# GroupNorm, 3x3 convolution with bias, and residual addition over 32 images

A Trainium2 kernel in raw Bass, and a series of changes to it. Each change is traced through the code, then its result is given.

The kernel takes the images in pairs with channels on partitions: tiles A and B hold the first 128 channels of the two images, and tile R holds the last 64 channels of both. Each pair runs in four row steps, and each step and tile is one unit, numbered 3 * k + t. The scalar engine normalises rows into norm, the vector engine forms the six-point row transform v, which is split into fp16 high and low parts, and the tensor engine multiplies them into three PSUM banks of one of two bank sets. The scalar engine drains bank 0 and the vector engine banks 1 and 2; the vector engine then forms four output rows per tile, adds them to xt, and the sync queue stores them. Counting semaphores order the engines, with m13_ready, halves and finished credited by FREE = 2 so that two units may be in PSUM, while the next pair's group statistics are computed between the units.

## The reference

~~~python
import numpy as np
import jax
import jax.numpy as jnp
def _softmax(x, axis=-1):
    return jax.nn.softmax(x, axis=axis)
def _gelu(x):
    return jax.nn.gelu(x, approximate=True)
def _silu(x):
    return jax.nn.silu(x)
def _sigmoid(x):
    return jax.nn.sigmoid(x)
def _layernorm(x, axis=-1, eps=1e-5):
    m = jnp.mean(x, axis=axis, keepdims=True)
    v = jnp.var(x, axis=axis, keepdims=True)
    return (x - m) / jnp.sqrt(v + eps)
def _scatter_add(tgt, idx, src, axis=0):
    return tgt.at[idx].add(src)
def _segment_sum(src, seg, n):
    return jax.ops.segment_sum(src, seg, n)
kernel_name = 'mk_conv_preact_d1_conv_nchw192_834165'
def setup_inputs(seed: int = 0):
    np.random.seed(seed)
    _w = jnp.asarray
    def _rec_inputs():
        import jax
        import jax.numpy as jnp
        _gk = jax.random.key(seed)
        x = -0.000357 + 1 * jax.random.normal(jax.random.fold_in(_gk, 1), (32, 192, 56, 56), jnp.float32)
        return x
    x = _rec_inputs()
    def _L0_conv_setup():
        import jax, jax.numpy as jnp
        import numpy as np
        B, CIN, H, W = (32, 192, 56, 56)
        COUT, K, PAD, STRIDE = (192, 3, 1, 1)
        key = jax.random.key(seed)
        k1, k2 = jax.random.split(key, 2)
        x = jax.random.normal(k1, (B, CIN, H, W), dtype=jnp.float32)
        weight = jax.random.normal(k2, (COUT, CIN * K * K), dtype=jnp.float32) * 0.02
        bias = jnp.zeros((COUT,), dtype=jnp.float32)
        return {'x': x, 'weight': weight, 'bias': bias}
    _L0_conv_all = _L0_conv_setup()
    _L0_conv_in = {k: v for k, v in _L0_conv_all.items() if k in ('weight', 'bias', )}
    del _L0_conv_all
    return {
        "x": x,
        "L0_conv_weight": _L0_conv_in["weight"],
        "L0_conv_bias": _L0_conv_in["bias"],
    }
def reference(x, L0_conv_weight, L0_conv_bias):
    import jax
    import jax.numpy as jnp
    def _L0_conv_ref(x, weight, bias):
        import jax, jax.numpy as jnp
        import numpy as np
        B, CIN, H, W = (32, 192, 56, 56)
        COUT, K, PAD, STRIDE = (192, 3, 1, 1)
        xp = jnp.pad(x, ((0, 0), (0, 0), (PAD, PAD), (PAD, PAD)))
        Bn, C, Hp, Wp = xp.shape
        Ho = (Hp - K) // STRIDE + 1
        Wo = (Wp - K) // STRIDE + 1
        patches = jnp.stack([xp[:, :, i:i + Ho * STRIDE:STRIDE, j:j + Wo * STRIDE:STRIDE] for i in range(K) for j in range(K)], axis=2)
        cols = patches.reshape(Bn, C * K * K, Ho * Wo)
        out = jnp.einsum('bkl,ok->bol', cols, weight) + bias[None, :, None]
        return out.reshape(Bn, COUT, Ho, Wo)
    def _gn(v, G=32, eps=1e-5):
        B_, C_, H_, W_ = v.shape
        g = v.reshape(B_, G, C_ // G, H_, W_)
        m = jnp.mean(g, axis=(2, 3, 4), keepdims=True)
        s = jnp.var(g, axis=(2, 3, 4), keepdims=True)
        return ((g - m) / jnp.sqrt(s + eps)).reshape(v.shape)
    def _ln_c(v, eps=1e-6):
        m = jnp.mean(v, axis=1, keepdims=True)
        s = jnp.var(v, axis=1, keepdims=True)
        return (v - m) / jnp.sqrt(s + eps)
    def _ln_t(v, eps=1e-5):
        m = jnp.mean(v, axis=-1, keepdims=True)
        s = jnp.var(v, axis=-1, keepdims=True)
        return (v - m) / jnp.sqrt(s + eps)
    def _to_tokens(v):
        B_, C_, H_, W_ = v.shape
        return v.reshape(B_, C_, H_ * W_).transpose(0, 2, 1)
    def _from_tokens(t, like):
        B_, C_, H_, W_ = like.shape
        return t.transpose(0, 2, 1).reshape(B_, C_, H_, W_)
    x = x + _L0_conv_ref(_gn(x), L0_conv_weight, L0_conv_bias)
    return x
_drawn_inputs = setup_inputs
def setup_inputs(seed=0):
    import zlib
    import numpy as np
    out = dict(_drawn_inputs(seed))
    spreads = {'L0_conv_bias': (0.0, 0.1)}
    factors = {}
    for name, (base, spread) in spreads.items():
        noise = np.random.default_rng([zlib.crc32(name.encode()), seed]).standard_normal(out[name].shape)
        drawn = base * np.exp(spread * noise) if base else spread * noise
        out[name] = jnp.asarray(drawn.astype(out[name].dtype))
    for name, factor in factors.items():
        out[name] = (out[name] * factor).astype(out[name].dtype)
    return out
~~~

## The kernel

This version passes the check below.

~~~python
from contextlib import ExitStack
import numpy as np
import concourse.bass as bass
from concourse import mybir
F32 = mybir.dt.float32
F16 = mybir.dt.float16
BF16 = mybir.dt.bfloat16
I32 = mybir.dt.int32
ALU = mybir.AluOpType
ACT = mybir.ActivationFunctionType
AX = mybir.AxisListType
P = 128
IMAGES, CH, H, W = 32, 192, 56, 56
REST = CH - P
GROUPS, EPS = 32, 1e-5
PER_GROUP = CH // GROUPS
KX = 3
TAPS = 3 * KX
PAIRS = IMAGES // 2
OUT = 4
POINTS = OUT + 2
TILES = (4, 4, 3, 3)
STEPS = len(TILES)
FIRST_ROW = [OUT * sum(TILES[:j]) for j in range(STEPS)]
MAXT = max(TILES)
WP = W + 2
assert OUT * sum(TILES) == H
SLOT = {1: 0, 3: 1, 2: 2, 4: 3, 0: 4, 5: 5}
BANKS = POINTS // 2
A, B, R = 0, 1, 2
V_SCALE = 32.0
U_SCALE = 2.0 ** 14
LEAST = 2.0 ** -100
EXPONENT = 0x7F800000
PROLOGUE = [(R, 0), (A, 0), (B, 0), (R, 1)]
LEAD = len(PROLOGUE)
def group_matrices():
    a = np.arange(P) // PER_GROUP
    r = (P + np.arange(P) % REST) // PER_GROUP
    image = np.arange(P) // REST
    aa = a[:, None] == a[None]
    ra = r[:, None] == a[None]
    ar = a[:, None] == r[None]
    rr = (r[:, None] == r[None]) & (image[:, None] == image[None])
    mats = [aa, ra & (image[:, None] == 0), ra & (image[:, None] == 1),
            ar & (image[None] == 0), ar & (image[None] == 1), rr]
    return (np.stack(mats, axis=1) / PER_GROUP).astype(np.float32)
AA, RA0, RA1, AR0, AR1, RR = range(6)
def preact_conv(nc, x, w_rows, w_cols, bias, matrices, identity, out):
    with ExitStack() as ctx:
        def sb(name, shape, dt=F32):
            return ctx.enter_context(nc.sbuf_tensor(name, shape, dt))
        def sem(name):
            return ctx.enter_context(nc.semaphore(name))
        xt = sb("xt", [P, 2, 3, H, W])
        norm = sb("norm", [P, 2, OUT * MAXT + 2, W])
        diff = sb("diff", [P, MAXT, OUT, W])
        quad = sb("quad", [P, MAXT, 2, W])
        v = sb("v", [P, MAXT, POINTS, W])
        va = sb("va", [P, 2, 2, 2, MAXT, POINTS, WP], F16)
        vr = sb("vr", [P, 2, MAXT, POINTS, WP], F16)
        st = sb("st", [P, 2, 2, 2, MAXT, POINTS, WP], F16)
        m13 = sb("m13", [P, 2, 2 * MAXT * W])
        sums = sb("sums", [P, 2, 2 * MAXT * W])
        difs = sb("difs", [P, 2, 2 * MAXT * W])
        part = sb("part", [P, MAXT, OUT, W])
        ua = sb("ua", [P, 2, POINTS, KX, CH], F16)
        ur = sb("ur", [P, POINTS, KX, CH], F16)
        ul = sb("ul", [P, POINTS, CH], F16)
        us = sb("us", [P, POINTS, CH], F16)
        mats = sb("mats", [P, 6, P])
        ident = sb("ident", [P, P])
        ones = sb("ones", [P, P])
        biases = sb("biases", [P, 2])
        unscale = sb("unscale", [P, 2])
        minus = sb("minus", [P, 2])
        scales = sb("scales", [P, 6, 2])
        diag = sb("diag", [P, 2, P])
        row_scale = sb("row_scale", [P, CH])
        unread = sb("unread", [P, H * W], BF16)
        total = sb("total", [P, 3])
        neg_mean = sb("neg_mean", [P, 3])
        squares = sb("squares", [P, 3])
        ch_mean = sb("ch_mean", [P, 3])
        ch_var = sb("ch_var", [P, 3])
        mean = sb("mean", [P, 3])
        dev = sb("dev", [P, 3])
        spread = sb("spread", [P, 3])
        ve = sb("ve", [P, 3])
        sd = sb("sd", [P, 3])
        r0 = sb("r0", [P, 3])
        r1 = sb("r1", [P, 3])
        rstd = sb("rstd", [P, 2, 3])
        shift = sb("shift", [P, 2, 3])
        flat = xt[:, 1, :, :, :].rearrange("p u h w -> p (u h w)")
        WIDE = TAPS * CH
        wr = [flat[:, i * WIDE:(i + 1) * WIDE] for i in (0, 1)]
        wc = [flat[:, i * WIDE:(i + 1) * WIDE].rearrange("p (i k o) -> p i k o", i=3, k=KX)
              for i in (2, 3)]
        FU = POINTS * KX * CH
        assert FU == 2 * WIDE
        u = flat[:, 0:FU].rearrange("p (s k o) -> p s k o", s=POINTS, k=KX)
        low_rest = flat[:, 4 * WIDE:4 * WIDE + FU // 2].bitcast(F16)\
            .rearrange("p (s k o) -> p s k o", s=POINTS, k=KX)
        ps = ctx.enter_context(nc.psum_tensor("ps", [P, 8, 512], F32))
        STAT = 2 * BANKS
        x_loaded = [[sem(f"x_loaded{p}{t}") for t in range(3)] for p in range(2)]
        rows_loaded = sem("rows_loaded")
        cols_loaded = sem("cols_loaded")
        const_loaded = sem("const_loaded")
        cleared = sem("cleared")
        set_dve = sem("set_dve")
        diag_ready = sem("diag_ready")
        spread_out = sem("spread_out")
        weights_ready = sem("weights_ready")
        summed = sem("summed")
        moments_in = sem("moments_in")
        moments_out = sem("moments_out")
        var_ready = sem("var_ready")
        sd_ready = sem("sd_ready")
        stat_dve = sem("stat_dve")
        rstd_ready = sem("rstd_ready")
        sp_passed = sem("sp_passed")
        edged = sem("edged")
        normed = sem("normed")
        diffed = sem("diffed")
        v_ready = sem("v_ready")
        high_ready = sem("high_ready")
        low_ready = [sem(f"low_ready{t}") for t in range(3)]
        stacked = [sem("stacked0"), sem("stacked1")]
        products = sem("products")
        m13_ready = sem("m13_ready")
        halves = sem("halves")
        combined = sem("combined")
        residual = sem("residual")
        finished = sem("finished")
        y_stored = [sem("y_stored0"), sem("y_stored1")]
        STACK_INC = 8 * 16
        UNIT_INC = [16, 16, 32]
        PAIR_STORED = STEPS * sum(UNIT_INC)
        FREE = 2
        CREDIT = 16
        def outside(j):
            return (j == 0) + (j == STEPS - 1)
        def edges_before(j, t):
            order = [(R, 0), (A, 0), (B, 0), (R, 1), (A, 1), (B, 1), (R, 2), (A, 2), (B, 2), (R, 3), (A, 3), (B, 3)]
            return sum(outside(jj) for _, jj in order[:order.index((t, j)) + 1])
        block = ctx.enter_context(nc.Block())
        @block.sync
        def _(sp):
            def load(first, par):
                for t in (A, B):
                    sp.dma_start(xt[:, par, t], x[bass.ds(first + t, 1), 0:P].rearrange("n c h w -> (n c) h w"))\
                      .then_inc(x_loaded[par][t], 16)
                for i in (0, 1):
                    sp.dma_start(xt[i * REST:(i + 1) * REST, par, R],
                                 x[bass.ds(first + i, 1), P:CH].rearrange("n c h w -> (n c) h w"))\
                      .then_inc(x_loaded[par][R], 16)
            def store(first, par, t, j):
                rows = slice(FIRST_ROW[j], FIRST_ROW[j] + OUT * TILES[j])
                if t != R:
                    sp.dma_start(out[bass.ds(first + t, 1), 0:P, rows].rearrange("n c h w -> (n c) h w"),
                                 xt[:, par, t, rows]).then_inc(y_stored[par], 16)
                else:
                    for i in (0, 1):
                        sp.dma_start(out[bass.ds(first + i, 1), P:CH, rows].rearrange("n c h w -> (n c) h w"),
                                     xt[i * REST:(i + 1) * REST, par, t, rows]).then_inc(y_stored[par], 16)
            def stack(j, sp_):
                n = TILES[j] * POINTS * WP
                for i in (0, 1):
                    mine = slice(i * REST, (i + 1) * REST)
                    high = vr[mine, 0].rearrange("p t s c -> p (t s c)")
                    low = vr[mine, 1].rearrange("p t s c -> p (t s c)")
                    s1 = st[:, sp_, i, 0].rearrange("p t s c -> p (t s c)")
                    s2 = st[:, sp_, i, 1].rearrange("p t s c -> p (t s c)")
                    sp.dma_start(s1[0:REST, 0:n], high[:, 0:n]).then_inc(stacked[sp_], 16)
                    sp.dma_start(s1[REST:P, 0:n], low[:, 0:n]).then_inc(stacked[sp_], 16)
                    sp.dma_start(s2[0:REST, 0:n], high[:, 0:n]).then_inc(stacked[sp_], 16)
                    sp.dma_start(s2[REST:P, 0:n - 1], high[:, 1:n]).then_inc(stacked[sp_], 16)
            sp.dma_start(wr[0], w_rows[0:P]).then_inc(rows_loaded, 16)
            for i in (0, 1):
                sp.dma_start(wr[1][i * REST:(i + 1) * REST], w_rows[P:CH]).then_inc(rows_loaded, 16)
            sp.dma_start(mats[:], matrices).then_inc(const_loaded, 16)
            sp.dma_start(ident[:], identity).then_inc(const_loaded, 16)
            sp.dma_start(biases[:, 0:1], bias[0:P]).then_inc(const_loaded, 16)
            for i in (0, 1):
                sp.dma_start(biases[i * REST:(i + 1) * REST, 1:2], bias[P:CH]).then_inc(const_loaded, 16)
            load(0, 0)
            sp.dma_start(wc[0], w_cols[0:P]).then_inc(cols_loaded, 16)
            for i in (0, 1):
                sp.dma_start(wc[1][i * REST:(i + 1) * REST], w_cols[P:CH]).then_inc(cols_loaded, 16)
            for par in (0, 1):
                sp.sem_inc(y_stored[par], CREDIT)
            for k in (0, 1):
                sp.wait_ge(low_ready[R], k + 1)
                stack(k, k % 2)
            sp.wait_ge(weights_ready, 1)
            def body(m, last=False):
                for par in (0, 1):
                    final = last and par == 1
                    first = 4 * m + 2 * par
                    if not final:
                        sp.wait_ge(y_stored[1 - par], PAIR_STORED * (m + par) + CREDIT)
                        sp.sem_inc(sp_passed, 1)
                        load(first + 2, 1 - par)
                    for j in range(STEPS):
                        k = 8 * m + 4 * par + j
                        for t in (A, B, R):
                            sp.wait_ge(finished, 3 * k + t + 1 + FREE)
                            sp.sem_inc(sp_passed, 1)
                            store(first, par, t, j)
                        if not (final and j >= 2):
                            sp.wait_ge(low_ready[R], k + 3)
                            sp.sem_inc(sp_passed, 1)
                            sp.wait_ge(products, 3 * BANKS * (k + 1))
                            stack((j + 2) % STEPS, j % 2)
            with sp.Fori(0, PAIRS // 2 - 1) as m:
                body(m)
            body(PAIRS // 2 - 1, last=True)
            for par in (0, 1):
                sp.wait_ge(y_stored[par], PAIR_STORED * PAIRS // 2 + CREDIT)
        @block.tensor
        def _(pe):
            def average(rnd):
                src = (ch_mean, spread)[rnd]
                terms = [(A, [(AA, A), (RA0, R)]), (B, [(AA, B), (RA1, R)]), (R, [(AR0, A), (AR1, B), (RR, R)])]
                for t, parts in terms:
                    for i, (mat, s) in enumerate(parts):
                        mm = nc.tensor.matmul(ps[:, STAT + rnd, t:t + 1], mats[:, mat], src[:, s:s + 1],
                                              start=(i == 0), stop=(i == len(parts) - 1))
                mm.then_inc(moments_out, 1)
            def bank_of_products(b, g_par, t, j):
                n, kp = TILES[j], j % 2
                images = (t,) if t != R else (0, 1)
                couts = slice(0, P) if t != R else slice(P, CH)
                for s in (2 * b, 2 * b + 1):
                    at_cols = slice((s % 2) * n * W, (s % 2 + 1) * n * W)
                    def parts(i, part, kx):
                        return va[:, kp, i, part, 0:n, s, kx:kx + W]
                    def stacks(i, which, kx):
                        return st[:, kp, i, which, 0:n, s, kx:kx + W]
                    terms = []
                    for kx in range(KX):
                        terms += [(ua[:, 0, s, kx, couts], parts, 0, kx),
                                  (ua[:, 1, s, kx, couts], parts, 0, kx),
                                  (ua[:, 0, s, kx, couts], parts, 1, kx)]
                    terms += [(ur[:, s, kx, couts], stacks, 0, kx) for kx in range(KX)]
                    terms += [(ul[:, s, couts], stacks, 0, KX - 1), (us[:, s, couts], stacks, 1, 0)]
                    for i_term, (lhs, tile_of, which, kx) in enumerate(terms):
                        for i in images:
                            at = slice(0, P) if t != R else slice(i * REST, (i + 1) * REST)
                            mm = nc.tensor.matmul(ps[at, BANKS * g_par + b, at_cols], lhs, tile_of(i, which, kx),
                                                  start=(i_term == 0), stop=(i_term == len(terms) - 1))
                mm.then_inc(products, 1)
            pe.wait_ge(const_loaded, 80)
            pe.wait_ge(cleared, 1)
            pe.wait_ge(diag_ready, 1)
            nc.tensor.matmul(ps[:, 0, 0:P], ones[:], diag[:, 0], start=True, stop=True)
            nc.tensor.matmul(ps[:, 1, 0:REST], ones[0:REST], diag[0:REST, 1, 0:REST], start=True, stop=True)\
              .then_inc(spread_out, 1)
            for rnd in (0, 1):
                pe.wait_ge(moments_in, rnd + 1)
                average(rnd)
            pe.wait_ge(weights_ready, 1)
            def body(n, last=False):
                for j in range(STEPS):
                    k = STEPS * n + j
                    for t in (A, B, R):
                        g_par = (j + t) % 2
                        if t != R:
                            pe.wait_ge(low_ready[t], k + 1)
                        if t == A:
                            pe.wait_ge(stacked[j % 2], STACK_INC * (2 * n + j // 2 + 1))
                        for b in range(BANKS):
                            rnd = {(2, B, 0): 0, (2, R, 0): 1}.get((j, t, b))
                            if rnd is not None and not last:
                                pe.wait_ge(moments_in, 2 * n + 3 + rnd)
                                average(rnd)
                            pe.wait_ge((m13_ready, halves, finished)[b], 3 * k + t + 1)
                            bank_of_products(b, g_par, t, j)
            with pe.Fori(0, PAIRS - 1) as n:
                body(n)
            body(PAIRS - 1, last=True)
        @block.scalar
        def _(act):
            SUM_STEPS = 7
            def x_flat(par, t):
                return xt[:, par, t].rearrange("p h w -> p (h w)")
            def sum_x(p, par, t, m):
                act.wait_ge(x_loaded[par][t], UNIT_INC[t] * (m + 1))
                if not (isinstance(p, int) and p == 0 and t == A):
                    act.wait_ge(summed, SUM_STEPS * p + t)
                nc.scalar.activation(unread[:], x_flat(par, t), ACT.Copy, accum_out=total[:, t:t + 1])\
                  .then_inc(summed, 1)
            def negate_means(p):
                act.wait_ge(summed, SUM_STEPS * p + 3)
                nc.scalar.mul(neg_mean[:], total[:], -1.0 / (H * W)).then_inc(summed, 1)
            def sum_squares(p, par, t):
                act.wait_ge(summed, SUM_STEPS * p + 4 + t)
                nc.scalar.activation(unread[:], x_flat(par, t), ACT.Square, bias=neg_mean[:, t:t + 1],
                                     accum_out=squares[:, t:t + 1]).then_inc(summed, 1)
            def deviation(p):
                act.wait_ge(var_ready, p + 1)
                nc.scalar.activation(sd[:], ve[:], ACT.Sqrt).then_inc(sd_ready, 1)
            def normalise(q_par, t, par, j):
                first, n = FIRST_ROW[j] - 1, OUT * TILES[j] + 2
                top, bottom = max(first, 0), min(first + n, H)
                nc.scalar.activation(norm[:, q_par, top - first:bottom - first], xt[:, par, t, top:bottom],
                                     ACT.Identity, bias=shift[:, par, t:t + 1], scale=rstd[:, par, t:t + 1])\
                  .then_inc(normed, 1)
            def high(q, t, j):
                n = TILES[j]
                act.wait_ge(v_ready, q + 1)
                to = va[:, j % 2, t, 0, 0:n] if t != R else vr[:, 0, 0:n]
                nc.scalar.copy(to[:, :, :, 1:1 + W].rearrange("p t s c -> p (t s) c"),
                               v[:, 0:n].rearrange("p t s c -> p (t s) c")).then_inc(high_ready, 1)
            for t in (A, B, R):
                sum_x(0, 0, t, 0)
            negate_means(0)
            for t in (A, B, R):
                sum_squares(0, 0, t)
            deviation(0)
            act.wait_ge(cleared, 3)
            act.wait_ge(const_loaded, 80)
            act.wait_ge(rstd_ready, 1)
            normalise(0, R, 0, 0)
            following = PROLOGUE[1:] + [(A, 1)]
            for q, (t, k) in enumerate(PROLOGUE):
                if q:
                    act.wait_ge(v_ready, q)
                nt, nk = following[q]
                normalise((q + 1) % 2, nt, 0, nk)
                if (t, k) == (R, 1):
                    act.wait_ge(stacked[0], STACK_INC)
                high(q, t, k)
            def m1_m3(k, j, t):
                n, g_par, c = TILES[j] * W, (j + t) % 2, t // 2
                act.wait_ge(products, BANKS * (3 * k + t) + 1)
                act.wait_ge(halves, 3 * k + t + 1)
                bank = ps[:, BANKS * g_par]
                nc.scalar.activation(m13[:, g_par, 0:n], bank[:, 0:n], ACT.Identity,
                                     bias=biases[:, c:c + 1], scale=unscale[:, c:c + 1])
                nc.scalar.mul(m13[:, g_par, n:2 * n], bank[:, n:2 * n], unscale[:, c:c + 1])\
                  .then_inc(m13_ready, 1)
            act.wait_ge(weights_ready, 1)
            m1_m3(0, 0, A)
            def body(m, last=False):
                for par in (0, 1):
                    final = last and par == 1
                    p, p_par = 2 * m + par + 1, 1 - par
                    for j in range(STEPS):
                        k = 8 * m + 4 * par + j
                        for t in (A, B, R):
                            if (j, t) == (2, B) and not final:
                                deviation(p)
                            ahead = {A: 1, B: 1, R: 2}[t]
                            if not (final and j + ahead >= STEPS):
                                if t == R:
                                    act.wait_ge(stacked[(j + 1) % 2],
                                                STACK_INC * (4 * m + 2 * par + (j + 1) // 2 + 1))
                                high(LEAD + 3 * k + t, t, (j + ahead) % STEPS)
                            if t != R:
                                m1_m3(k, j, t + 1)
                            elif not (final and j == STEPS - 1):
                                m1_m3(k + 1, (j + 1) % STEPS, A)
                            nt, nj = (t + 1) % 3, j + {A: 1, B: 2, R: 2}[t]
                            if (j, t) == (2, B) and not final:
                                act.wait_ge(rstd_ready, p + 1)
                            if not (final and nj >= STEPS):
                                normalise((LEAD + j + t + 1) % 2, nt, (par + nj // STEPS) % 2, nj % STEPS)
                            if final:
                                continue
                            if (j, t) == (0, B):
                                sum_x(p, p_par, A, m + par)
                            if (j, t) == (0, R):
                                sum_x(p, p_par, B, m + par)
                                sum_x(p, p_par, R, m + par)
                            if (j, t) == (1, A):
                                negate_means(p)
                                sum_squares(p, p_par, A)
                            if (j, t) == (1, B):
                                sum_squares(p, p_par, B)
                                sum_squares(p, p_par, R)
            with act.Fori(0, PAIRS // 2 - 1) as m:
                body(m)
            body(PAIRS // 2 - 1, last=True)
        @block.vector
        def _(dve):
            setup_steps = [0]
            def link(ins):
                setup_steps[0] += 1
                ins.then_inc(set_dve, 1)
                dve.wait_ge(set_dve, setup_steps[0])
            CHAIN = 13
            def link_stat(ins, p, i):
                ins.then_inc(stat_dve, 1)
                dve.wait_ge(stat_dve, CHAIN * p + i)
            def channel_moments(p):
                dve.wait_ge(summed, 7 * p + 7)
                link_stat(nc.vector.tensor_scalar(ch_mean[:], neg_mean[:], -1.0, None, ALU.mult), p, 1)
                link_stat(nc.vector.tensor_scalar(ch_var[:], squares[:], 1.0 / (H * W), None, ALU.mult), p, 2)
                dve.sem_inc(moments_in, 1)
            def group_mean(p):
                dve.wait_ge(moments_out, 2 * p + 1)
                link_stat(nc.vector.tensor_copy(mean[:], ps[:, STAT, 0:3]), p, 3)
                link_stat(nc.vector.tensor_tensor(dev[:], ch_mean[:], mean[:], ALU.subtract), p, 4)
                link_stat(nc.vector.tensor_tensor(dev[:], dev[:], dev[:], ALU.mult), p, 5)
                link_stat(nc.vector.tensor_tensor(spread[:], dev[:], ch_var[:], ALU.add), p, 6)
                dve.sem_inc(moments_in, 1)
            def group_var(p):
                dve.wait_ge(moments_out, 2 * p + 2)
                link_stat(nc.vector.tensor_scalar(ve[:], ps[:, STAT + 1, 0:3], EPS, None, ALU.add), p, 7)
                dve.sem_inc(var_ready, 1)
            def group_rstd(p, par):
                dve.wait_ge(sd_ready, p + 1)
                link_stat(nc.vector.reciprocal(r0[:], sd[:]), p, 8)
                link_stat(nc.vector.tensor_tensor(r1[:], ve[:], r0[:], ALU.mult), p, 9)
                link_stat(nc.vector.scalar_tensor_tensor(r1[:], r1[:], -0.5, r0[:], ALU.mult, ALU.mult), p, 10)
                link_stat(nc.vector.tensor_scalar(r1[:], r1[:], V_SCALE, 1.5 * V_SCALE, ALU.mult, ALU.add), p, 11)
                link_stat(nc.vector.tensor_tensor(rstd[:, par], r0[:], r1[:], ALU.mult), p, 12)
                link_stat(nc.vector.scalar_tensor_tensor(shift[:, par], mean[:], -1.0, rstd[:, par],
                                                         ALU.mult, ALU.mult), p, 13)
                dve.sem_inc(rstd_ready, 1)
            def set_edges(q_par, j):
                if j == 0:
                    nc.vector.memset(norm[:, q_par, 0], 0.0).then_inc(edged, 1)
                if j == STEPS - 1:
                    nc.vector.memset(norm[:, q_par, OUT * TILES[j] + 1], 0.0).then_inc(edged, 1)
            def differences(q, q_par, j, p, t):
                n = TILES[j]
                dve.wait_ge(normed, q + 1)
                if outside(j):
                    dve.wait_ge(edged, 6 * p + edges_before(j, t))
                g = norm[:, q_par]
                nc.vector.tensor_tensor(diff[:, 0:n].rearrange("p t i c -> p (t i c)"),
                                        g[:, 2:OUT * n + 2].rearrange("p h c -> p (h c)"),
                                        g[:, 0:OUT * n].rearrange("p h c -> p (h c)"), ALU.subtract)
                d12 = g[:, 1:1 + OUT * n].rearrange("p (t i) c -> p t (i c)", i=OUT)[:, :, 0:2 * W]
                d34 = g[:, 1:1 + OUT * n].rearrange("p (t i) c -> p t (i c)", i=OUT)[:, :, 2 * W:4 * W]
                nc.vector.scalar_tensor_tensor(quad[:, 0:n].rearrange("p t i c -> p t (i c)"), d12, -4.0, d34,
                                               ALU.mult, ALU.add).then_inc(diffed, 1)
            def transform(q, j):
                n = TILES[j]
                dve.wait_ge(diffed, q + 1)
                d01 = diff[:, 0:n, 0:2].rearrange("p t i c -> p t (i c)")
                d23 = diff[:, 0:n, 2:4].rearrange("p t i c -> p t (i c)")
                nc.vector.scalar_tensor_tensor(v[:, 0:n, 4:6].rearrange("p t i c -> p t (i c)"), d01, -4.0, d23,
                                               ALU.mult, ALU.add)
                for i, f in ((3, 2.0), (4, -2.0)):
                    nc.vector.scalar_tensor_tensor(v[:, 0:n, SLOT[i]], diff[:, 0:n, 1], f, diff[:, 0:n, 2],
                                                   ALU.mult, ALU.add)
                nc.vector.tensor_tensor(v[:, 0:n, SLOT[1]], quad[:, 0:n, 1], quad[:, 0:n, 0], ALU.add)
                nc.vector.tensor_tensor(v[:, 0:n, SLOT[2]], quad[:, 0:n, 1], quad[:, 0:n, 0], ALU.subtract)\
                  .then_inc(v_ready, 1)
            def low(q, t, j):
                n = TILES[j]
                dve.wait_ge(high_ready, q + 1)
                src = va[:, j % 2, t] if t != R else vr
                view = lambda part_: src[:, part_, 0:n, :, 1:1 + W].rearrange("p t s c -> p (t s) c")
                nc.vector.tensor_tensor(view(1), v[:, 0:n].rearrange("p t s c -> p (t s) c"), view(0),
                                        ALU.subtract).then_inc(low_ready[t], 1)
            def form_halves(k, t, g_par, j):
                n, c = 2 * TILES[j] * W, t // 2
                dve.wait_ge(m13_ready, 3 * k + t + 1 + FREE)
                dve.wait_ge(products, 3 * BANKS * k + BANKS * t + 2)
                m24 = ps[:, BANKS * g_par + 1, 0:n]
                nc.vector.scalar_tensor_tensor(sums[:, g_par, 0:n], m24, unscale[:, c:c + 1], m13[:, g_par, 0:n],
                                               ALU.mult, ALU.add)
                nc.vector.scalar_tensor_tensor(difs[:, g_par, 0:n], m24, minus[:, c:c + 1], m13[:, g_par, 0:n],
                                               ALU.mult, ALU.add).then_inc(halves, 1)
            def combine(k, t, g_par, j, rows):
                n = TILES[j]
                if rows[0] == 0:
                    dve.wait_ge(halves, 3 * k + t + 1 + FREE)
                for row in rows:
                    src, f = (sums, difs)[row % 2], 2.0 ** row
                    one, two = (src[:, g_par, i * n * W:(i + 1) * n * W].rearrange("p (t c) -> p t c", c=W)
                                for i in (0, 1))
                    ins = nc.vector.scalar_tensor_tensor(part[:, 0:n, row], two, f, one, ALU.mult, ALU.add)
                if rows[-1] == OUT - 1:
                    ins.then_inc(combined, 1)
            def add_x(k, t, par, j):
                n = TILES[j]
                dve.wait_ge(combined, 3 * k + t + 1)
                y = xt[:, par, t, FIRST_ROW[j]:FIRST_ROW[j] + OUT * n].rearrange("p h c -> p (h c)")
                nc.vector.tensor_tensor(y, part[:, 0:n].rearrange("p t i c -> p (t i c)"), y, ALU.add)\
                  .then_inc(residual, 1)
            def finish(k, t, g_par, par, j):
                n, c = TILES[j], t // 2
                dve.wait_ge(residual, 3 * k + t + 1)
                dve.wait_ge(products, 3 * BANKS * k + BANKS * t + 3)
                y = xt[:, par, t, FIRST_ROW[j]:FIRST_ROW[j] + OUT * n].rearrange("p (t i) c -> p t i c", i=OUT)
                for i, row in ((0, 0), (1, 3)):
                    m = ps[:, BANKS * g_par + 2, i * n * W:(i + 1) * n * W].rearrange("p (t c) -> p t c", c=W)
                    ins = nc.vector.scalar_tensor_tensor(y[:, :, row], m, unscale[:, c:c + 1], y[:, :, row],
                                                         ALU.mult, ALU.add)
                ins.then_inc(finished, 1)
            nc.vector.memset(ones[:], 1.0).then_inc(cleared, 1)
            for tile_ in (va[:].rearrange("p a b c t s w -> p (a b c t s) w"),
                          vr[:].rearrange("p c t s w -> p (c t s) w")):
                nc.vector.memset(tile_[:, :, 0:WP:WP - 1], 0.0).then_inc(cleared, 1)
            for banks_free in (m13_ready, halves, finished):
                dve.sem_inc(banks_free, FREE)
            dve.wait_ge(rows_loaded, 48)
            for c in (0, 1):
                nc.vector.tensor_reduce(scales[:, 0, c:c + 1], wr[c], AX.X, ALU.max).then_inc(set_dve, 1)
                nc.vector.tensor_reduce(scales[:, 1, c:c + 1], wr[c], AX.X, ALU.min).then_inc(set_dve, 1)
            setup_steps[0] = 4
            dve.wait_ge(set_dve, 4)
            link(nc.vector.scalar_tensor_tensor(scales[:, 2], scales[:, 1], -1.0, scales[:, 0],
                                                ALU.mult, ALU.max))
            link(nc.vector.tensor_scalar(scales[:, 3], scales[:, 2], LEAST, None, ALU.max))
            link(nc.vector.tensor_scalar(scales[:, 4].bitcast(I32), scales[:, 3].bitcast(I32), EXPONENT, None,
                                         ALU.bitwise_and))
            link(nc.vector.tensor_scalar(unscale[:], scales[:, 4], 1.0 / (U_SCALE * V_SCALE), None, ALU.mult))
            link(nc.vector.tensor_scalar(minus[:], unscale[:], -1.0, None, ALU.mult))
            link(nc.vector.reciprocal(scales[:, 5], unscale[:]))
            dve.wait_ge(const_loaded, 80)
            for c in (0, 1):
                link(nc.vector.tensor_scalar(diag[:, c], ident[:], scales[:, 5, c:c + 1], 1.0 / V_SCALE,
                                             ALU.mult, ALU.mult))
            dve.sem_inc(diag_ready, 1)
            dve.wait_ge(spread_out, 1)
            link(nc.vector.tensor_copy(row_scale[:, 0:P], ps[:, 0, 0:P]))
            link(nc.vector.tensor_copy(row_scale[:, P:CH], ps[:, 1, 0:REST]))
            dve.wait_ge(cols_loaded, 48)
            def weights(c):
                g = wc[c]
                for i in range(3):
                    for kx in range(KX):
                        ins = nc.vector.tensor_tensor(g[:, i, kx], g[:, i, kx], row_scale[:], ALU.mult)
                link(ins)
                g0, g1, g2 = (g[:, i].rearrange("p k o -> p (k o)") for i in range(3))
                to = {i: u[:, SLOT[i]].rearrange("p k o -> p (k o)") for i in range(POINTS)}
                nc.vector.tensor_scalar(to[0], g0, 0.25, None, ALU.mult)
                nc.vector.tensor_copy(to[5], g2)
                nc.vector.tensor_tensor(to[1], g0, g2, ALU.add)
                link(nc.vector.scalar_tensor_tensor(to[3], g2, 4.0, g0, ALU.mult, ALU.add))
                nc.vector.tensor_tensor(to[2], to[1], g1, ALU.subtract)
                link(nc.vector.scalar_tensor_tensor(to[4], g1, -2.0, to[3], ALU.mult, ALU.add))
                nc.vector.tensor_tensor(to[1], to[1], g1, ALU.add)
                link(nc.vector.scalar_tensor_tensor(to[3], g1, 2.0, to[3], ALU.mult, ALU.add))
                for i, f in ((1, -1.0 / 6), (2, -1.0 / 6), (3, 1.0 / 24), (4, 1.0 / 24)):
                    ins = nc.vector.tensor_scalar(to[i], to[i], f, None, ALU.mult)
                link(ins)
                high_, low_ = (ua[:, 0], ua[:, 1]) if c == 0 else (ur[:], low_rest)
                link(nc.vector.tensor_copy(high_, u))
                link(nc.vector.tensor_tensor(low_, u, high_, ALU.subtract))
            weights(0)
            channel_moments(0)
            group_mean(0)
            group_var(0)
            group_rstd(0, 0)
            for q_, (_, k) in enumerate(PROLOGUE[:2]):
                set_edges(q_, k)
            for q, (t, k) in enumerate(PROLOGUE):
                differences(q, q % 2, k, 0, t)
                if q == 1:
                    set_edges(0, PROLOGUE[2][1])
                transform(q, k)
                low(q, t, k)
                if q == 0:
                    weights(1)
                    for i in (0, 1):
                        mine = slice(i * REST, (i + 1) * REST)
                        link(nc.vector.tensor_copy(us[mine], low_rest[mine, :, i]))
                    link(nc.vector.tensor_copy(ul[:], low_rest[:, :, KX - 1]))
                    dve.sem_inc(weights_ready, 1)
            def body(m, last=False):
                for par in (0, 1):
                    final = last and par == 1
                    p, p_par = 2 * m + par + 1, 1 - par
                    for j in range(STEPS):
                        k = 8 * m + 4 * par + j
                        for t in (A, B, R):
                            g_par = (j + t) % 2
                            q, q_par = LEAD + 3 * k + t, (LEAD + j + t) % 2
                            ahead = {A: 1, B: 1, R: 2}[t]
                            jj = (j + ahead) % STEPS
                            of = 2 * m + par + (j + ahead) // STEPS
                            prepares = not (final and j + ahead >= STEPS)
                            form_halves(k, t, g_par, j)
                            if prepares:
                                differences(q, q_par, jj, of, t)
                            nj = j + {A: 1, B: 2, R: 2}[t]
                            if not (final and nj >= STEPS):
                                set_edges(1 - q_par, nj % STEPS)
                            if not final and (j, t) == (2, B):
                                group_var(p)
                            combine(k, t, g_par, j, (0, 1))
                            if prepares:
                                transform(q, jj)
                            combine(k, t, g_par, j, (2, 3))
                            if not final and (j, t) == (1, R):
                                channel_moments(p)
                            add_x(k, t, par, j)
                            if not final and (j, t) == (2, B):
                                group_rstd(p, p_par)
                            if prepares:
                                low(q, t, jj)
                            finish(k, t, g_par, par, j)
                            if not final and (j, t) == (2, A):
                                group_mean(p)
            with dve.Fori(0, PAIRS // 2 - 1) as m:
                body(m)
            body(PAIRS // 2 - 1, last=True)
def kernel(x, L0_conv_weight, L0_conv_bias):
    import concourse.bacc as bacc
    from concourse.bass_utils import run_bass_kernel_spmd
    weight = np.ascontiguousarray(L0_conv_weight)
    arrays = {
        "x": np.ascontiguousarray(x),
        "w_rows": weight,
        "w_cols": np.ascontiguousarray(weight.reshape(CH, CH, 3, KX).transpose(1, 2, 3, 0)),
        "bias": np.ascontiguousarray(L0_conv_bias).reshape(CH, 1),
        "matrices": group_matrices(),
        "identity": np.eye(P, dtype=np.float32),
    }
    nc = bacc.Bacc("TRN2", target_bir_lowering=False, num_devices=1)
    args = [nc.dram_tensor(name, a.shape, F32, kind="ExternalInput").ap() for name, a in arrays.items()]
    out = nc.dram_tensor("out", (IMAGES, CH, H, W), F32, kind="ExternalOutput").ap()
    preact_conv(nc, *args, out)
    r = run_bass_kernel_spmd(nc, [arrays], core_ids=[0])
    return r.results[0]["out"]
~~~

## The check

Each version is built for the chip and then run in the instruction-level simulator with its race detector on. The run must end, and the outputs must be finite and agree with the reference within bounds. A version can fail by a data race (a PSUM bank conflict among them), a semaphore race, a deadlock, NaN or inf, wrong values, a read of memory that it has not written, or a refusal by the build. The simulator fills memory that was never written with NaN and refuses most reads of bytes that still belong to an earlier tile.

## Change 1, to the kernel above

~~~diff
--- before.py
+++ after.py
@@ -19,7 +19,7 @@
 PAIRS = IMAGES // 2
 OUT = 4
 POINTS = OUT + 2
-TILES = (4, 4, 3, 3)
+TILES = (4, 4, 4, 2)
 STEPS = len(TILES)
 FIRST_ROW = [OUT * sum(TILES[:j]) for j in range(STEPS)]
 MAXT = max(TILES)
@@ -206,7 +206,7 @@
                     for j in range(STEPS):
                         k = 8 * m + 4 * par + j
                         for t in (A, B, R):
-                            sp.wait_ge(finished, 3 * k + t + 1 + FREE)
+                            sp.wait_ge(finished, 3 * k + t + 1 + 2)
                             sp.sem_inc(sp_passed, 1)
                             store(first, par, t, j)
                         if not (final and j >= 2):
@@ -267,6 +267,7 @@
                     k = STEPS * n + j
                     for t in (A, B, R):
                         g_par = (j + t) % 2
+                        pe.wait_ge(finished, 3 * k + t + 1)
                         if t != R:
                             pe.wait_ge(low_ready[t], k + 1)
                         if t == A:
~~~

The change retiles the 56 rows as (4, 4, 4, 2), writes FREE as a literal 2 in one sync-queue wait, and makes the tensor engine wait on finished at each unit's start. Two things are to be checked: whether finished can reach 3 * k + t + 1 without any product of that unit, and whether normalise and set_edges fill every row of norm that differences reads.

Setup runs `dve.sem_inc(banks_free, FREE)`, so finished starts at 2, and `finish` adds 1 per unit. With u = 3 * k + t, the new wait asks for u - 1 finishes, that is, units through u - 2. `finish` of u - 2 waits for `products` through its own third bank. Its trip also waits for `high`, which the scalar engine issues before `m1_m3` of u - 1. In trip (2, B), `group_var` needs average(1), issued in unit (2, R); that unit's wait needs only (2, A) finished, which precedes `group_var`. Likewise `group_mean` in trip (2, A) needs average(0) of unit (2, B), whose wait needs (1, R) finished, earlier in the vector engine's program. No product of u is needed, and the literal 2 equals FREE.

FIRST_ROW becomes 0, 16, 32, 48, and `differences` reads rows 0 to 4n + 1. Steps 1 and 2 get rows 0 to 17 from `normalise`. Step 0 gets rows 1 to 17, and `set_edges` zeroes row 0. Step 3 copies x rows 47 to 55 into rows 0 to 8, and `set_edges` zeroes row 4 * 2 + 1 = 9. The count in edged stays 6 per pair, so every row read is written and awaited.

Verdict: it passes the check.

Result: the version passed the check.

## Change 2, to the kernel above

~~~diff
--- before.py
+++ after.py
@@ -63,7 +63,7 @@
         m13 = sb("m13", [P, 2, 2 * MAXT * W])
         sums = sb("sums", [P, 2, 2 * MAXT * W])
         difs = sb("difs", [P, 2, 2 * MAXT * W])
-        part = sb("part", [P, MAXT, OUT, W])
+        part = sb("part", [P, 2, MAXT, OUT, W])
         ua = sb("ua", [P, 2, POINTS, KX, CH], F16)
         ur = sb("ur", [P, POINTS, KX, CH], F16)
         ul = sb("ul", [P, POINTS, CH], F16)
@@ -132,8 +132,10 @@
         m13_ready = sem("m13_ready")
         halves = sem("halves")
         combined = sem("combined")
-        residual = sem("residual")
         finished = sem("finished")
+        added = sem("added")
+        in_place = sem("in_place")
+        pool_passed = sem("pool_passed")
         y_stored = [sem("y_stored0"), sem("y_stored1")]
         STACK_INC = 8 * 16
         UNIT_INC = [16, 16, 32]
@@ -206,7 +208,7 @@
                     for j in range(STEPS):
                         k = 8 * m + 4 * par + j
                         for t in (A, B, R):
-                            sp.wait_ge(finished, 3 * k + t + 1 + FREE)
+                            sp.wait_ge(in_place, 3 * k + t + 1 + FREE)
                             sp.sem_inc(sp_passed, 1)
                             store(first, par, t, j)
                         if not (final and j >= 2):
@@ -384,6 +386,23 @@
             with act.Fori(0, PAIRS // 2 - 1) as m:
                 body(m)
             body(PAIRS // 2 - 1, last=True)
+        @block.gpsimd
+        def _(pool):
+            def body(m):
+                for par in (0, 1):
+                    for j in range(STEPS):
+                        n, rows = TILES[j], slice(FIRST_ROW[j], FIRST_ROW[j] + OUT * TILES[j])
+                        for t in (A, B, R):
+                            k = 8 * m + 4 * par + j
+                            pool.wait_ge(finished, 3 * k + t + 1 + FREE)
+                            pool.sem_inc(pool_passed, 1)
+                            pool.dma_start(xt[:, par, t, rows].rearrange("p h c -> p (h c)"),
+                                           part[:, (j + t) % 2, 0:n].rearrange("p t i c -> p (t i c)"),
+                                           accum_op=ALU.add).then_inc(added, 16)
+                            pool.wait_ge(added, 16 * (3 * k + t + 1))
+                            pool.sem_inc(in_place, 1)
+            with pool.Fori(0, PAIRS // 2) as m:
+                body(m)
         @block.vector
         def _(dve):
             setup_steps = [0]
@@ -476,31 +495,24 @@
                     src, f = (sums, difs)[row % 2], 2.0 ** row
                     one, two = (src[:, g_par, i * n * W:(i + 1) * n * W].rearrange("p (t c) -> p t c", c=W)
                                 for i in (0, 1))
-                    ins = nc.vector.scalar_tensor_tensor(part[:, 0:n, row], two, f, one, ALU.mult, ALU.add)
+                    ins = nc.vector.scalar_tensor_tensor(part[:, g_par, 0:n, row], two, f, one, ALU.mult, ALU.add)
                 if rows[-1] == OUT - 1:
                     ins.then_inc(combined, 1)
-            def add_x(k, t, par, j):
-                n = TILES[j]
+            def finish(k, t, g_par, j):
+                n, c = TILES[j], t // 2
                 dve.wait_ge(combined, 3 * k + t + 1)
-                y = xt[:, par, t, FIRST_ROW[j]:FIRST_ROW[j] + OUT * n].rearrange("p h c -> p (h c)")
-                nc.vector.tensor_tensor(y, part[:, 0:n].rearrange("p t i c -> p (t i c)"), y, ALU.add)\
-                  .then_inc(residual, 1)
-            def finish(k, t, g_par, par, j):
-                n, c = TILES[j], t // 2
-                dve.wait_ge(residual, 3 * k + t + 1)
                 dve.wait_ge(products, 3 * BANKS * k + BANKS * t + 3)
-                y = xt[:, par, t, FIRST_ROW[j]:FIRST_ROW[j] + OUT * n].rearrange("p (t i) c -> p t i c", i=OUT)
                 for i, row in ((0, 0), (1, 3)):
                     m = ps[:, BANKS * g_par + 2, i * n * W:(i + 1) * n * W].rearrange("p (t c) -> p t c", c=W)
-                    ins = nc.vector.scalar_tensor_tensor(y[:, :, row], m, unscale[:, c:c + 1], y[:, :, row],
-                                                         ALU.mult, ALU.add)
+                    y = part[:, g_par, 0:n, row]
+                    ins = nc.vector.scalar_tensor_tensor(y, m, unscale[:, c:c + 1], y, ALU.mult, ALU.add)
                 ins.then_inc(finished, 1)
             nc.vector.memset(ones[:], 1.0).then_inc(cleared, 1)
             for tile_ in (va[:].rearrange("p a b c t s w -> p (a b c t s) w"),
                           vr[:].rearrange("p c t s w -> p (c t s) w")):
                 nc.vector.memset(tile_[:, :, 0:WP:WP - 1], 0.0).then_inc(cleared, 1)
-            for banks_free in (m13_ready, halves, finished):
-                dve.sem_inc(banks_free, FREE)
+            for free in (m13_ready, halves, finished, in_place):
+                dve.sem_inc(free, FREE)
             dve.wait_ge(rows_loaded, 48)
             for c in (0, 1):
                 nc.vector.tensor_reduce(scales[:, 0, c:c + 1], wr[c], AX.X, ALU.max).then_inc(set_dve, 1)
@@ -587,18 +599,18 @@
                                 set_edges(1 - q_par, nj % STEPS)
                             if not final and (j, t) == (2, B):
                                 group_var(p)
+                            dve.wait_ge(in_place, 3 * k + t + 1)
                             combine(k, t, g_par, j, (0, 1))
                             if prepares:
                                 transform(q, jj)
                             combine(k, t, g_par, j, (2, 3))
                             if not final and (j, t) == (1, R):
                                 channel_moments(p)
-                            add_x(k, t, par, j)
                             if not final and (j, t) == (2, B):
                                 group_rstd(p, p_par)
                             if prepares:
                                 low(q, t, jj)
-                            finish(k, t, g_par, par, j)
+                            finish(k, t, g_par, j)
                             if not final and (j, t) == (2, A):
                                 group_mean(p)
             with dve.Fori(0, PAIRS // 2 - 1) as m:
~~~

The change replaces add_x by accumulating DMAs from the gpsimd queue, double-buffers part, and signals each completed addition through in_place. Two things are to be checked: whether in_place >= 3 * k + t + 1 guarantees that the half of part which combine overwrites is no longer being read, and whether normalise has read its rows of xt before an accumulation alters them.

in_place starts at FREE = 2 and gains 1 after `pool.wait_ge(added, 16 * (3 * k + t + 1))`. The DMA page of the Trainium skill says only the full 16 shows that all data landed; one addition is in flight at a time, so counts do not mix. With u = 3 * k + t, in_place >= u + 1 means u - 1 additions done, through unit u - 2. The half (j + t) % 2 has the parity of u, so its last reader was the addition of u - 2. That addition, like those queued before it, needs only `finish` of its own unit, earlier in the vector engine's program, so the wait closes no circle. `store` asks for u + 3, which is u + 1 additions.

An addition for step j alters the rows from FIRST_ROW[j] to FIRST_ROW[j] + OUT * TILES[j] - 1. The last `normalise` to read one of them is step j + 1 of the same tile; for j = 3 it is step 3 itself, awaited before that step's trips begin. For A and B, `differences` waits on its normed in trip (j, t) itself, ahead of `finish`; for R, one step earlier. gpsimd waits for finished, so each read precedes the write.

Verdict: it passes the check.

Result: the version passed the check.

## Change 3, on top of change 2

~~~diff
--- before.py
+++ after.py
@@ -269,12 +269,13 @@
                     k = STEPS * n + j
                     for t in (A, B, R):
                         g_par = (j + t) % 2
+                        pe.wait_ge(finished, 3 * k + t + 1)
                         if t != R:
                             pe.wait_ge(low_ready[t], k + 1)
                         if t == A:
                             pe.wait_ge(stacked[j % 2], STACK_INC * (2 * n + j // 2 + 1))
                         for b in range(BANKS):
-                            rnd = {(2, B, 0): 0, (2, R, 0): 1}.get((j, t, b))
+                            rnd = {(2, A, 1): 0, (2, B, 0): 1}.get((j, t, b))
                             if rnd is not None and not last:
                                 pe.wait_ge(moments_in, 2 * n + 3 + rnd)
                                 average(rnd)
~~~

The change adds a wait on finished at each unit's start on the tensor engine and moves the two average calls to (2, A, 1) and (2, B, 0). Two things are to be checked: whether both moments_in counts can be reached without any product queued behind those waits, and whether finished can reach 3 * k + t + 1 before the unit's first bank is computed.

Setup leaves moments_in at 2; for p = n + 1, `channel_moments` makes it 2n + 3 and `group_mean` 2n + 4. `channel_moments` runs in the vector trip (1, R) after `form_halves`, which needs bank 1 of (1, R). Its summed count arrives in the scalar trip (1, B), behind `m1_m3` of (1, R). Both precede (2, A, 1). `group_mean` follows `finish` of (2, A), whose three banks are queued before (2, B, 0), and its moments_out comes from (2, A, 1). `low` in that trip needs `high`, which the scalar engine issues before `m1_m3` of (2, B). Neither count needs a product behind its wait.

finished starts at 2, so with u = 3 * k + t the new wait asks for units through u - 2. That unit's `combine` waits for additions through u - 4, its `low` for `high`, issued ahead of `m1_m3` of u - 1, and its `finish` for its own third bank. Where u is (3, A), `finish` of (2, B) follows `group_rstd`. `deviation` there follows `m1_m3` of (2, B), and average(1) precedes that unit's products. All of this is earlier on the tensor queue, so finished arrives before bank 0 of u.

Verdict: it passes the check.

Result: the version passed the check.

## Change 4, to the kernel above

~~~diff
--- before.py
+++ after.py
@@ -267,12 +267,13 @@
                     k = STEPS * n + j
                     for t in (A, B, R):
                         g_par = (j + t) % 2
+                        pe.wait_ge(finished, 3 * k + t + 1)
                         if t != R:
                             pe.wait_ge(low_ready[t], k + 1)
                         if t == A:
                             pe.wait_ge(stacked[j % 2], STACK_INC * (2 * n + j // 2 + 1))
                         for b in range(BANKS):
-                            rnd = {(2, B, 0): 0, (2, R, 0): 1}.get((j, t, b))
+                            rnd = {(2, A, 1): 0, (2, B, 0): 1}.get((j, t, b))
                             if rnd is not None and not last:
                                 pe.wait_ge(moments_in, 2 * n + 3 + rnd)
                                 average(rnd)
~~~

The change makes the tensor engine wait on finished before each unit and issues the two average calls earlier, at (2, A, 1) and (2, B, 0). Two things are to be checked: whether the new wait on finished depends only on units already computed, and whether channel_moments and group_mean can raise moments_in without m1_m3 or finish needing a product still behind average.

The three bank semaphores receive FREE = 2 in setup, and `finish` raises finished once per unit. With u = 3 * k + t, `pe.wait_ge(finished, 3 * k + t + 1)` is met by the credit for u = 0 and 1, and otherwise needs `finish` of u - 2. That call waits for residual of its own unit and `products` at 3 * (u - 2) + 3. Its vector trip also takes `normalise` output issued in scalar trip u - 3 and `high` from trip u - 2, ahead of `m1_m3` for u - 1. In trip (2, B), `group_var` and `group_rstd` also need average(1), queued ahead of that unit's products. So only computed units are involved.

At (2, A, 1) the queue already holds all of (1, R) and bank 0 of (2, A). `channel_moments` in vector trip (1, R) needs summed from the end of scalar trip (1, B), where the last `m1_m3` used bank 0 of (1, R). At (2, B, 0), `group_mean` needs average(0), already issued, and `finish` of (2, A), whose third bank is queued earlier. `m1_m3` of (2, B), the first reader behind average(1), comes after the `high` which that trip needs. Both counts arrive.

Verdict: it passes the check.

Result: the version passed the check.

## Change 5, on top of change 2

~~~diff
--- before.py
+++ after.py
@@ -511,8 +511,8 @@
             for tile_ in (va[:].rearrange("p a b c t s w -> p (a b c t s) w"),
                           vr[:].rearrange("p c t s w -> p (c t s) w")):
                 nc.vector.memset(tile_[:, :, 0:WP:WP - 1], 0.0).then_inc(cleared, 1)
-            for free in (m13_ready, halves, finished, in_place):
-                dve.sem_inc(free, FREE)
+            for banks_free in (m13_ready, halves, finished):
+                dve.sem_inc(banks_free, FREE)
             dve.wait_ge(rows_loaded, 48)
             for c in (0, 1):
                 nc.vector.tensor_reduce(scales[:, 0, c:c + 1], wr[c], AX.X, ALU.max).then_inc(set_dve, 1)
~~~

The change drops in_place from the semaphores that the vector engine raises by FREE during setup. Two things are to be checked: whether the gpsimd increments alone bring in_place to 3 * k + t + 1 before each combine, and whether in_place reaches the 3 * k + t + 1 + FREE that store waits for, up to the last unit.

In the first unit, k = 0 and t = A, the vector engine runs `form_halves` and `differences` and then meets `dve.wait_ge(in_place, 3 * k + t + 1)`, which asks for 1. in_place now starts at 0, and its only increment is `pool.sem_inc(in_place, 1)`. Ahead of that, gpsimd waits for finished >= 0 + 0 + 1 + FREE = 3. finished holds its credit of 2, and the third count comes from `finish` of (0, A), which stands behind the vector engine's own wait. The circle is closed.

The others stop behind it. The tensor engine gets through banks 0 and 1 of (0, R), as m13_ready and halves have each reached 3, and parks at its bank 2 on finished >= 3. The scalar engine waits in `high` for v_ready >= 5, whose `transform` follows the blocked `combine`.

`store` is also starved: its last wait asks for 3 * 63 + 2 + 3 = 194, while gpsimd can give 192. The blocked `combine` comes first, in the first unit, so the kernel deadlocks.

Verdict: it deadlocks.

Result: the version deadlocked.

~~~text
DeadlockException: Deadlock detected!
simulate(): machine quiescent with 41 timeline(s) still parked — deadlock:
  core 0 I-1036: parked on DeviceAcquire { device: Engine { engine: PE, component: WAIT_STAGE }, role: OTHER, parts: DeviceParts { mask: 65535, mode: 0 } }
  core 0 I-1036: parked on SemWait { wait: SyncWait { sync_type: semaphore, id: 136, ant_name: Some("finished"), wait_mode: sem_ge_reg, wait_value: None, wait_reg: Some("PE_tmp_919") }, receive_overhead_ns: 29 }
  core 0 I-1037: parked on DeviceAcquire { device: Engine { engine: PE, component: WAIT_STAGE }, role: OTHER, parts: DeviceParts { mask: 65535, mode: 0 } }
  core 0 I-1038: parked on DeviceAcquire { device: Engine { engine: PE, component: WAIT_STAGE }, role: OTHER, parts: DeviceParts { mask: 65535, mode: 0 } }
[cut]
~~~

## Change 6, to the kernel above

~~~diff
--- before.py
+++ after.py
@@ -594,13 +594,16 @@
                             if not final and (j, t) == (1, R):
                                 channel_moments(p)
                             add_x(k, t, par, j)
-                            if not final and (j, t) == (2, B):
-                                group_rstd(p, p_par)
                             if prepares:
                                 low(q, t, jj)
                             finish(k, t, g_par, par, j)
-                            if not final and (j, t) == (2, A):
+                            if final:
+                                continue
+                            if (j, t) == (1, R):
                                 group_mean(p)
+                            if (j, t) == (2, A):
+                                group_var(p)
+                                group_rstd(p, p_par)
             with dve.Fori(0, PAIRS // 2 - 1) as m:
                 body(m)
             body(PAIRS // 2 - 1, last=True)
~~~

The change places a group_mean call after finish at (1, R), and group_var and group_rstd calls after finish at (2, A). Two things are to be checked: whether the tensor and scalar engines can deliver moments_out and sd_ready while the vector engine waits there, and whether stat_dve and var_ready advance per pair by exactly what link_stat and deviation count on.

`group_mean` in trip (1, R) waits for average(0), issued at (2, B, 0). Before it stand the products of (2, A), whose bank waits need units through (1, B), and moments_in, raised earlier in the same trip. In trip (2, A), `group_var` waits for average(1) at (2, R, 0), behind products of (2, B) that need units through (1, R). `deviation` follows `m1_m3` of (2, B), whose bank 0 is then computed. Both engines deliver.

The older `group_var(p)` at (2, B), before `combine`, still stands, so it runs twice per pair. stat_dve gains 14 per pair against CHAIN = 13. Setup leaves 13, and p = 1 leaves 27. For p = 2, `channel_moments` makes 28 and 29. The copy into mean makes 30, but its link waits for 13 * 2 + 3 = 29, already reached. The subtract into dev then reads mean with nothing ordering it after the copy. The VectorE page of the Trainium skill says same-engine order does not make such a read safe.

var_ready also gains 2, which frees `deviation` early, but only later, in scalar trip (2, B). The race on mean comes first.

Verdict: it fails with a data race.

Result: the version failed with a data race.

~~~text
RaceCondition: Single-core race (core 0)
READ(mean) without proper synchronization with prior op WRITE(mean) which is DVE instruction #445, but this READ is only synchronized with DVE instructions through #441.
Prior Instruction I-5319 : DVE TensorCopy wait:S[moments_out]>=R[DVE_tmp_5316] out=[dt.float32@mean_set:[[3, 128], [1, 3]]] in=[dt.float32@ps_set+3072:[[4096, 128], [1, 3]]]  update:S[stat_dve]++1
Current Instruction I-5323 : DVE TensorTensor wait:S[stat_dve]>=R[DVE_tmp_5320] out=[dt.float32@dev_set:[[3, 128], [1, 3]]] in=[dt.float32@ch_mean_set:[[3, 128], [1, 3]], dt.float32@mean_set:[[3, 128], [1, 3]]] op=AluOpType.subtract  update:S[stat_dve]++1
~~~
